# A change to a kernel

A Trainium2 kernel in raw Bass. Each change is traced through the code before it is run; then its result is given, and at the end why.

## The inputs

From the reference program:

~~~python
kernel_name = 'mk_adj_seq_d1_adj_r2_011d78'
_drawn_inputs = setup_inputs
def setup_inputs(seed: int=0):
    np.random.seed(seed)
    _w = jnp.asarray
    def _rec_inputs():
        import jax
        import jax.numpy as jnp
        _gk = jax.random.key(seed)
        x = -0.0005207 + 1.001 * jax.random.normal(jax.random.fold_in(_gk, 1), (8192, 128), jnp.float32)
        _a = jax.random.bernoulli(jax.random.fold_in(_gk, 2), 0.000488281, (8192, 8192))
        _a = jnp.logical_or(_a, jnp.swapaxes(_a, -1, -2))
        _a = jnp.logical_or(_a, jnp.eye(8192, dtype=bool))
        adj = _a.astype(jnp.int32)
        return (x, adj)
    x, adj = _rec_inputs()
    def _L0_gnn_setup():
        import jax, jax.numpy as jnp
        import numpy as np
        B, D = (4096, 128)
        EPS = 1e-05
        NEG_SLOPE = 0.2
        FILL_VAL = -1000000000.0
        def _layer_norm(x, gamma, beta):
            mu = jnp.mean(x, axis=-1, keepdims=True)
            var = jnp.mean(jnp.square(x - mu), axis=-1, keepdims=True)
            return (x - mu) * jax.lax.rsqrt(var + EPS) * gamma + beta
        key = jax.random.key(seed)
        ks = jax.random.split(key, 8)
        h = jax.random.normal(ks[0], (B, D), dtype=jnp.float32)
        adj = jax.random.randint(ks[1], (B, B), 0, 2, dtype=jnp.int32)
        W_w = jax.random.normal(ks[2], (D, D), dtype=jnp.float32) / np.sqrt(D)
        a1 = jax.random.normal(ks[3], (D,), dtype=jnp.float32) / np.sqrt(2 * D)
        a2 = jax.random.normal(ks[4], (D,), dtype=jnp.float32) / np.sqrt(2 * D)
        gamma = 1.0 + 0.02 * jax.random.normal(ks[5], (D,), dtype=jnp.float32)
        beta = 0.02 * jax.random.normal(ks[6], (D,), dtype=jnp.float32)
        return {'h': h, 'adj': adj, 'W_w': W_w, 'a1': a1, 'a2': a2, 'gamma': gamma, 'beta': beta}
    _L0_gnn_all = _L0_gnn_setup()
    _L0_gnn_in = {k: v for k, v in _L0_gnn_all.items() if k in ('W_w', 'a1', 'a2', 'gamma', 'beta')}
    del _L0_gnn_all
    return {'x': x, 'adj': adj, 'L0_gnn_W_w': _L0_gnn_in['W_w'], 'L0_gnn_a1': _L0_gnn_in['a1'], 'L0_gnn_a2': _L0_gnn_in['a2'], 'L0_gnn_gamma': _L0_gnn_in['gamma'], 'L0_gnn_beta': _L0_gnn_in['beta']}
def setup_inputs(seed=0):
    import zlib
    import numpy as np
    out = dict(_drawn_inputs(seed))
    spreads = {}
    factors = {}
    for name, (base, spread) in spreads.items():
        noise = np.random.default_rng([zlib.crc32(name.encode()), seed]).standard_normal(out[name].shape)
        drawn = base * np.exp(spread * noise) if base else spread * noise
        out[name] = jnp.asarray(drawn.astype(out[name].dtype))
    for name, factor in factors.items():
        out[name] = (out[name] * factor).astype(out[name].dtype)
    return out
~~~

## The kernel

This version passes the check below.

~~~python
from contextlib import ExitStack
from functools import partial
import concourse.bass as bass
from concourse import mybir
F32 = mybir.dt.float32
F32R = mybir.dt.float32r
BF16 = mybir.dt.bfloat16
I32 = mybir.dt.int32
U16 = mybir.dt.uint16
ALU = mybir.AluOpType
ACT = mybir.ActivationFunctionType
AX_X = mybir.AxisListType.X
RMAX = bass.bass_isa.ReduceOp.max
P = 128
N = 8192
D = 128
NB = N // P
SLOPE = 0.2
EPS = 1e-5
TINY = 1e-37
GB = 4
GI = GB * P
NG = N // GI
PAIR = 2
STEPS = NB // PAIR
CS = 4
CJ = CS * PAIR * P
BUFS = 4
BODY = CS * BUFS
BODIES = STEPS // BODY
SLOTS = 4
LOOK = SLOTS
DC = D + 2
TW = DC + D
DB = D + 1
CONV = 1
SPLIT = 256
XB = 8
XG = NB // XB
PER_BANK = 3
BANKS = (XB + PER_BANK - 1) // PER_BANK
PIECE = NB // 4
def gat_kernel(nc, x, adj, w, a1, a2, gamma, beta, out):
    ctx = ExitStack()
    with ctx:
        def sb(name, shape, dt=F32):
            return ctx.enter_context(nc.sbuf_tensor(name, shape, dt))
        def sem(name):
            return ctx.enter_context(nc.semaphore(name))
        adj_sb = sb("adj_sb", [P, BUFS, GB * CJ], I32)
        adj_bf = sb("adj_bf", [P, SLOTS, GB, PAIR * P], BF16)
        table = sb("table", [P, NB, TW], F32R)
        table_b = sb("table_b", [P, NB, DB], BF16)
        p_rows = sb("p_rows", [P, 2, GI])
        wgt = sb("wgt", [P, SLOTS, PAIR * GI])
        wgt_h = sb("wgt_h", [P, SLOTS, PAIR * GI], F32R)
        wgt_l = sb("wgt_l", [P, SLOTS, PAIR * GI], BF16)
        sums = sb("sums", [P, GB, TW])
        work = sb("work", [P, GB, D])
        x_res = sb("x_res", [P, GB, D])
        ident_bf = sb("ident_bf", [P, P], BF16)
        zeros = sb("zeros", [P, P], BF16)
        a_sb = sb("a_sb", [P, 2])
        gamma_sb = sb("gamma_sb", [P, D])
        beta_sb = sb("beta_sb", [P, D])
        top = sb("top", [P, 2])
        q_cols = sb("q_cols", [P, NB])
        g_cols = sb("g_cols", [P, NB])
        den = sb("den", [P, GB])
        rden = sb("rden", [P, GB])
        stats = sb("stats", [P, GB, 6])
        mean_sum = sb("mean_sum", [P, GB])
        mean_gap = sb("mean_gap", [P, GB])
        sq_sum = sb("sq_sum", [P, GB])
        var_eps = sb("var_eps", [P, GB])
        neg_mean = sb("neg_mean", [P, GB])
        rstd = sb("rstd", [P, GB])
        shift = sb("shift", [P, GB])
        minus_half = sb("minus_half", [P, GB])
        at_ps = ctx.enter_context(nc.psum_tensor("at_ps", [P, SLOTS, 512], F32))
        acc = ctx.enter_context(nc.psum_tensor("acc", [P, GB, 512], F32))
        p_dram = nc.dram_tensor("p_dram", [NB, P], F32, kind="Internal").ap()
        agg = sums[:, :, 0:D]
        spare = sums[:, :, :].rearrange("p b k -> p (b k)")
        w_sb, ident, p_t = spare[:, 0:D], spare[:, D:2 * D], spare[0:NB, 2 * D:2 * D + P]
        wt = spare[:, 3 * D:3 * D + DC]
        s_cols = spare[:, 4 * D + 2:4 * D + 2 + 2 * NB].rearrange("p (b o) -> p b o", o=2)
        gap = spare[:, 5 * D + 2:5 * D + 2 + NB]
        rise = spare[:, 5 * D + 2 + NB:5 * D + 2 + 2 * NB]
        p_cols = spare[:, 6 * D + 2:6 * D + 2 + NB]
        x_st = [wgt[:, u, :].rearrange("p (b k) -> p b k", b=XB) for u in range(2)]
        xt_sb = [wgt[:, 2 + u, :] for u in range(2)]
        xt_ps = [at_ps[:, 2 * u:2 * u + 2, :].rearrange("p a k -> p (a k)") for u in range(2)]
        misc = acc[:, BANKS, :]
        wh = adj_sb[:, 2:4, :].bitcast(F32).rearrange("p a (b k) -> p (a b) k", k=D)
        qh_all, ql_all = table[:, :, 0:D], table[:, :, DC:DC + D]
        w_loaded = sem("w_loaded")
        affine_loaded = sem("affine_loaded")
        x_loaded = [sem(f"x_loaded{u}") for u in range(2)]
        x_turned = sem("x_turned")
        xt_ready = sem("xt_ready")
        wh_ps = sem("wh_ps")
        wh_ready = sem("wh_ready")
        ident_zero = sem("ident_zero")
        consts_ready = sem("consts_ready")
        wt_ps = sem("wt_ps")
        wt_ready = sem("wt_ready")
        top_part = sem("top_part")
        top_ready = sem("top_ready")
        gap_ready = sem("gap_ready")
        factors_ready = sem("factors_ready")
        p_turned = sem("p_turned")
        p_t_ready = sem("p_t_ready")
        p_stored = sem("p_stored")
        p_loaded = sem("p_loaded")
        scaled = sem("scaled")
        qh_ready = sem("qh_ready")
        table_dve = sem("table_dve")
        table_pool = sem("table_pool")
        adj_loaded = [sem(f"adj_loaded{k}") for k in range(BUFS)]
        conv_act = sem("conv_act")
        conv_dve = sem("conv_dve")
        at_ready = sem("at_ready")
        e_ready = sem("e_ready")
        eh_ready = sem("eh_ready")
        el_dve = sem("el_dve")
        el_pool = sem("el_pool")
        used = sem("used")
        group_done = sem("group_done")
        acc_free = sem("acc_free")
        numer_ready = sem("numer_ready")
        den_ready = sem("den_ready")
        rden_ready = sem("rden_ready")
        agg_ready = sem("agg_ready")
        neg_ready = sem("neg_ready")
        elu_ready = sem("elu_ready")
        elu_sum = sem("elu_sum")
        x_res_loaded = sem("x_res_loaded")
        y_ready = sem("y_ready")
        stats_ready = sem("stats_ready")
        pair_ready = sem("pair_ready")
        moment_ready = sem("moment_ready")
        var_ready = sem("var_ready")
        rstd_ready = sem("rstd_ready")
        shift_ready = sem("shift_ready")
        norm_ready = sem("norm_ready")
        gamma_done = sem("gamma_done")
        out_ready = sem("out_ready")
        out_stored = sem("out_stored")
        def xacc_of(b):
            c = (b % PER_BANK) * DC
            return acc[:, b // PER_BANK, c:c + DC]
        def blocks_in(bank):
            return min(PER_BANK, XB - bank * PER_BANK)
        def rows_of(t, first, blocks):
            return t[bass.ds(first * P, blocks * P), :].rearrange("(b p) k -> p b k", p=P)
        def ahead_of(s):
            a = s + LOOK
            return (a // CS) % BUFS, a % CS, a // BODY
        def columns(t, buf, k, lo, hi):
            c = k * PAIR * P
            return t[:, buf, :].rearrange("p (b j) -> p b j", b=GB)[:, lo:hi, c:c + PAIR * P]
        block = ctx.enter_context(nc.Block())
        @block.sync
        def _(sp):
            def load_chunk(g, c, buf):
                src = adj[bass.ds(g * GI, GI), bass.ds(c * CJ, CJ)].rearrange("(b p) j -> p b j", p=P)
                sp.dma_start(adj_sb[:, buf, :].rearrange("p (b j) -> p b j", b=GB), src).then_inc(adj_loaded[buf], 16)
            def load_quad(g, quad):
                for k in range(BUFS):
                    sp.wait_ge(conv_act, g * STEPS + (quad * BUFS + k - BUFS + 1) * CS)
                    sp.wait_ge(conv_dve, g * STEPS + (quad * BUFS + k - BUFS + 1) * CS)
                    load_chunk(g, quad * BUFS + k, k)
            def load_p(g):
                row = p_dram[bass.ds(g * GB, GB), :].rearrange("(o b) p -> o (b p)", o=1)
                sp.dma_start(p_rows[:, bass.ds(g % 2, 1), :],
                             row.broadcast_to([P, GI])).then_inc(p_loaded, 16)
            def load_x(g):
                sp.wait_ge(y_ready, g * GB)
                sp.dma_start(x_res[:, :, :], rows_of(x, g * GB, GB)).then_inc(x_res_loaded, 16)
            def store(g):
                sp.wait_ge(out_ready, g * GB + GB)
                sp.dma_start(rows_of(out, g * GB, GB), work[:, :, :]).then_inc(out_stored, 16)
            sp.dma_start(w_sb[:, :], w).then_inc(w_loaded, 16)
            sp.dma_start(a_sb[:, 0:1], a1.rearrange("(k o) -> k o", o=1)).then_inc(w_loaded, 16)
            sp.dma_start(a_sb[:, 1:2], a2.rearrange("(k o) -> k o", o=1)).then_inc(w_loaded, 16)
            for u in range(2):
                sp.dma_start(x_st[u], rows_of(x, u * XB, XB)).then_inc(x_loaded[u], 16)
            with sp.Fori(1, XG // 2) as n:
                for u in range(2):
                    sp.wait_ge(x_turned, n * 2 + (u - 1))
                    sp.dma_start(x_st[u], rows_of(x, (n * 2 + u) * XB, XB)).then_inc(x_loaded[u], 16)
            sp.dma_start(gamma_sb[:, :], gamma.partition_broadcast(P)).then_inc(affine_loaded, 16)
            sp.dma_start(beta_sb[:, :], beta.partition_broadcast(P)).then_inc(affine_loaded, 16)
            load_chunk(0, 0, 0)
            load_chunk(0, 1, 1)
            sp.wait_ge(p_t_ready, 1)
            sp.dma_start(p_dram, p_t[:, :]).then_inc(p_stored, 16)
            sp.wait_ge(p_stored, 16)
            load_p(0)
            sp.wait_ge(table_dve, 5)
            sp.wait_ge(table_pool, 2)
            load_chunk(0, 2, 2)
            load_chunk(0, 3, 3)
            load_quad(0, 1)
            load_p(1)
            load_quad(1, 0)
            load_x(0)
            with sp.Fori(1, NG - 1) as g:
                load_quad(g, 1)
                sp.wait_ge(e_ready, g * STEPS)
                load_p(g + 1)
                load_quad(g + 1, 0)
                load_x(g)
                store(g - 1)
            load_quad(NG - 1, 1)
            load_x(NG - 1)
            store(NG - 2)
            store(NG - 1)
            sp.wait_ge(out_stored, 16 * NG + 16)
        @block.tensor
        def _(pe):
            def turn_tiles(slot):
                tile = at_ps[:, slot, :].bitcast(BF16)
                for k in range(PAIR):
                    for b in range(GB):
                        c = (k * GB + b) * P
                        mm = nc.tensor.transpose(tile[:, c:c + P], adj_bf[:, slot, b, k * P:(k + 1) * P], ident_bf[:, :])
                mm.then_inc(at_ready, 1)
            def multiply(step, j, slot):
                pe.wait_ge(eh_ready, step + 1)
                for k in range(PAIR):
                    row = table[:, bass.ds(j + k, 1), :].rearrange("p o k -> p (o k)")
                    for b in range(GB):
                        c = k * GI + b * P
                        nc.tensor.matmul(acc[:, b, 0:TW], wgt_h[:, slot, c:c + P], row,
                                         start=False, stop=False, skip_group_check=True)
                pe.wait_ge(el_dve, step + (SLOTS + 1))
                pe.wait_ge(el_pool, step + (SLOTS + 1))
                for k in range(PAIR):
                    row = table_b[:, bass.ds(j + k, 1), :].rearrange("p o k -> p (o k)")
                    for b in range(GB):
                        c = k * GI + b * P
                        mm = nc.tensor.matmul(acc[:, b, 0:DB], wgt_l[:, slot, c:c + P], row,
                                              start=False, stop=False, skip_group_check=True)
                mm.then_inc(used, 1)
            def turn_ahead(step, slot):
                pe.wait_ge(conv_act, step + (LOOK + 1))
                pe.wait_ge(conv_dve, step + (LOOK + 1))
                pe.wait_ge(e_ready, step + (LOOK - SLOTS + 1))
                turn_tiles(slot)
            def open_group(g):
                for b in range(GB):
                    pe.wait_ge(acc_free, g * GB + (b + 1))
                    nc.tensor.matmul(acc[:, b, 0:2], zeros[:, :], zeros[:, 0:2], start=True, stop=False,
                                     skip_group_check=True)
            def close_group():
                for b in range(GB):
                    mm = nc.tensor.matmul(acc[:, b, 0:2], zeros[:, :], zeros[:, 0:2], start=False, stop=True,
                                          skip_group_check=True)
                mm.then_inc(group_done, 1)
            def body_steps(g, body, ahead=BODY):
                for s in range(BODY):
                    step = g * STEPS + body * BODY + s
                    multiply(step, (body * BODY + s) * PAIR, s % SLOTS)
                    if s < ahead:
                        turn_ahead(step, s % SLOTS)
            pe.wait_ge(consts_ready, 4)
            pe.wait_ge(w_loaded, 16 * 3)
            nc.tensor.transpose(misc[:, 0:D], w_sb[:, :], ident[:, :])
            nc.tensor.matmul(misc[:, D:DC], w_sb[:, :], a_sb[:, :], start=True, stop=True).then_inc(wt_ps, 1)
            pe.wait_ge(wt_ready, 1)
            def turn_x(m, u, pair, first):
                pe.wait_ge(x_loaded[u], pair * 16 + 16)
                if not first:
                    pe.wait_ge(xt_ready, m - 1)
                for b in range(XB):
                    mm = nc.tensor.transpose(xt_ps[u][:, b * P:(b + 1) * P], x_st[u][:, b, :], ident[:, :])
                mm.then_inc(x_turned, 1)
            def project(m, u, first):
                pe.wait_ge(xt_ready, m + 1)
                if not first:
                    pe.wait_ge(wh_ready, m)
                for b in range(XB):
                    mm = nc.tensor.matmul(xacc_of(b), xt_sb[u][:, b * P:(b + 1) * P], wt[:, :], start=True, stop=True)
                mm.then_inc(wh_ps, 1)
            turn_x(0, 0, 0, True)
            turn_x(1, 1, 0, True)
            project(0, 0, True)
            project(1, 1, False)
            with pe.Fori(1, XG // 2) as n:
                turn_x(n * 2, 0, n, False)
                turn_x(n * 2 + 1, 1, n, False)
                project(n * 2, 0, False)
                project(n * 2 + 1, 1, False)
            pe.wait_ge(factors_ready, 3)
            nc.tensor.transpose(misc[0:NB, 0:P], p_cols[:, :], ident[:, :]).then_inc(p_turned, 1)
            for step in range(LOOK):
                if step == 0:
                    pe.wait_ge(xt_ready, XG)
                pe.wait_ge(conv_act, step + 1)
                pe.wait_ge(conv_dve, step + 1)
                turn_tiles(step)
            pe.wait_ge(table_dve, 5)
            pe.wait_ge(table_pool, 2)
            pe.wait_ge(wh_ready, XG)
            pe.wait_ge(p_t_ready, 1)
            with pe.Fori(0, NG - 1) as g:
                open_group(g)
                with pe.Fori(0, BODIES) as body:
                    body_steps(g, body)
                close_group()
            open_group(NG - 1)
            with pe.Fori(0, BODIES - 1) as body:
                body_steps(NG - 1, body)
            body_steps(NG - 1, BODIES - 1, BODY - LOOK)
            close_group()
        @block.scalar
        def _(act):
            def convert(step, buf, k, slot, first=False):
                if not first:
                    act.wait_ge(at_ready, step - (SLOTS - 1))
                nc.scalar.copy(adj_bf[:, slot, CONV:GB, :], columns(adj_sb, buf, k, CONV, GB)).then_inc(conv_act, 1)
            def convert_ahead(g, body, s):
                buf, k, use = ahead_of(s)
                if k == 0:
                    act.wait_ge(adj_loaded[buf], (g * BODIES + body) * 16 + (1 + use) * 16)
                convert(g * STEPS + body * BODY + (s + LOOK), buf, k, s % SLOTS)
            def high_part(step, slot):
                act.wait_ge(e_ready, step + 1)
                act.wait_ge(used, step + 1)
                nc.scalar.copy(wgt_h[:, slot, :], wgt[:, slot, :]).then_inc(eh_ready, 1)
            def take_sums(g):
                act.wait_ge(group_done, g + 1)
                for b in range(GB):
                    nc.scalar.copy(sums[:, b, :], acc[:, b, 0:TW]).then_inc(acc_free, 1)
            def divide(g, b):
                act.wait_ge(rden_ready, g + 1)
                act.wait_ge(numer_ready, g * GB + (b + 1))
                nc.scalar.activation(agg[:, b, :], agg[:, b, :], ACT.Copy, scale=rden[:, b:b + 1]).then_inc(agg_ready, 1)
            def negative(g):
                act.wait_ge(agg_ready, g * GB + GB)
                act.wait_ge(out_stored, g * 16 + 16)
                nc.scalar.activation(work[:, :, :], agg[:, :, :], ACT.Relu, scale=-1.0).then_inc(neg_ready, 1)
            def exponential(g):
                act.wait_ge(neg_ready, g + 1)
                nc.scalar.activation(work[:, :, :], work[:, :, :], ACT.Exp, scale=-1.0).then_inc(elu_ready, 1)
            def positive(g):
                nc.scalar.activation(agg[:, :, :], agg[:, :, :], ACT.Relu).then_inc(elu_ready, 1)
            def normalise(g, b):
                act.wait_ge(shift_ready, g + 1)
                nc.scalar.activation(work[:, b, :], agg[:, b, :], ACT.Identity, scale=rstd[:, b:b + 1],
                                     bias=shift[:, b:b + 1]).then_inc(norm_ready, 1)
            finals = {0: [take_sums], 9: [negative], 11: [exponential], 13: [positive]}
            for b in range(GB):
                finals[4 + b] = [partial(divide, b=b)]
                finals[25 + b] = [partial(normalise, b=b)]
            act.wait_ge(wt_ps, 1)
            nc.scalar.copy(wt[:, :], misc[:, 0:DC]).then_inc(wt_ready, 1)
            def copy_xt(m, u, first):
                act.wait_ge(x_turned, m + 1)
                if not first:
                    act.wait_ge(wh_ps, m - 1)
                nc.scalar.copy(xt_sb[u], xt_ps[u]).then_inc(xt_ready, 1)
            copy_xt(0, 0, True)
            copy_xt(1, 1, True)
            with act.Fori(1, XG // 2) as n:
                for u in range(2):
                    copy_xt(n * 2 + u, u, False)
            act.wait_ge(gap_ready, 2)
            nc.scalar.activation(p_cols[:, :], rise[:, :], ACT.Exp, scale=SLOPE - 1.0).then_inc(factors_ready, 1)
            nc.scalar.activation(q_cols[:, :], gap[:, :], ACT.Exp, scale=SLOPE).then_inc(factors_ready, 1)
            nc.scalar.activation(g_cols[:, :], gap[:, :], ACT.Exp, scale=1.0 - SLOPE).then_inc(factors_ready, 1)
            act.wait_ge(factors_ready, 2)
            nc.scalar.copy(table[:, :, D:D + 1], q_cols[:, :].rearrange("p (b o) -> p b o", o=1)).then_inc(qh_ready, 1)
            act.wait_ge(p_turned, 1)
            nc.scalar.copy(p_t[:, :], misc[0:NB, 0:P]).then_inc(p_t_ready, 1)
            for n in range(NB // PIECE):
                act.wait_ge(scaled, n + 1)
                nc.scalar.copy(qh_all[:, n * PIECE:(n + 1) * PIECE, :],
                               wh[:, n * PIECE:(n + 1) * PIECE, :]).then_inc(qh_ready, 1)
            def steps(g, body, last=None, ahead=BODY):
                for s in range(BODY):
                    if s < ahead:
                        convert_ahead(g, body, s)
                    high_part(g * STEPS + body * BODY + s, s % SLOTS)
                    if last is not None:
                        for final in finals.get(body * BODY + s, []):
                            final(last)
            act.wait_ge(adj_loaded[0], 16)
            for k in range(LOOK):
                convert(k, 0, k, k, first=True)
            with act.Fori(0, BODIES) as body:
                steps(0, body)
            with act.Fori(1, NG - 1) as g:
                for body in range(BODIES):
                    steps(g, body, g - 1)
            steps(NG - 1, 0, NG - 2)
            steps(NG - 1, BODIES - 1, NG - 2, ahead=BODY - LOOK)
            for s in sorted(finals):
                for final in finals[s]:
                    final(NG - 1)
        @block.vector
        def _(dve):
            def convert(step, buf, k, slot, first=False):
                if not first:
                    dve.wait_ge(at_ready, step - (SLOTS - 1))
                nc.vector.tensor_copy(adj_bf[:, slot, 0:CONV, :], columns(adj_sb, buf, k, 0, CONV)).then_inc(conv_dve, 1)
            def convert_ahead(g, body, s):
                buf, k, use = ahead_of(s)
                if k == 0:
                    dve.wait_ge(adj_loaded[buf], (g * BODIES + body) * 16 + (1 + use) * 16)
                convert(g * STEPS + body * BODY + (s + LOOK), buf, k, s % SLOTS)
            def weights(g, step, j, slot):
                dve.wait_ge(at_ready, step + 1)
                dve.wait_ge(el_dve, step + 1)
                dve.wait_ge(el_pool, step + 1)
                for k in range(PAIR):
                    ins = nc.vector.scalar_tensor_tensor(
                        out=wgt[:, slot, k * GI:(k + 1) * GI],
                        in0=p_rows[:, bass.ds(g % 2, 1), :].rearrange("p o i -> p (o i)"),
                        scalar=g_cols[:, bass.ds(j + k, 1)],
                        in1=at_ps[:, slot, :].bitcast(U16)[:, k * GI:(k + 1) * GI],
                        op0=ALU.max, op1=ALU.min)
                ins.then_inc(e_ready, 1)
            def low_part(step, slot):
                dve.wait_ge(eh_ready, step + 1)
                nc.vector.tensor_tensor(wgt_l[:, slot, 0:SPLIT], wgt[:, slot, 0:SPLIT],
                                        wgt_h[:, slot, 0:SPLIT].bitcast(F32), ALU.subtract).then_inc(el_dve, 1)
            def invert(g):
                dve.wait_ge(acc_free, g * GB + 2 * GB)
                nc.vector.scalar_tensor_tensor(out=den[:, :], in0=sums[:, :, D:D + 1].rearrange("p b o -> p (b o)"),
                                               scalar=TINY, in1=sums[:, :, D + 1:DC].rearrange("p b o -> p (b o)"),
                                               op0=ALU.max, op1=ALU.add).then_inc(den_ready, 1)
                dve.wait_ge(den_ready, g + 1)
                nc.vector.reciprocal(rden[:, :], den[:, :]).then_inc(rden_ready, 1)
            def numerator(g, b):
                nc.vector.tensor_tensor(agg[:, b, :], agg[:, b, :], sums[:, b, DC:TW], ALU.add).then_inc(numer_ready, 1)
            def join_elu(g, b):
                dve.wait_ge(elu_ready, g * 2 + 2)
                nc.vector.scalar_tensor_tensor(out=agg[:, b, :], in0=work[:, b, :], scalar=-1.0, in1=agg[:, b, :],
                                               op0=ALU.add, op1=ALU.add).then_inc(elu_sum, 1)
            def residual(g, b):
                dve.wait_ge(elu_sum, g * GB + (b + 1))
                dve.wait_ge(x_res_loaded, g * 16 + 16)
                nc.vector.tensor_tensor(agg[:, b, :], agg[:, b, :], x_res[:, b, :], ALU.add).then_inc(y_ready, 1)
            def statistics(g, b):
                dve.wait_ge(y_ready, g * GB + (b + 1))
                nc.vector.bn_stats(stats[:, b, :], agg[:, b, :]).then_inc(stats_ready, 1)
            def moments(g):
                def stat(k):
                    return stats[:, :, k:k + 1].rearrange("p b o -> p (b o)")
                dve.wait_ge(stats_ready, g * GB + GB)
                nc.vector.tensor_tensor(mean_sum[:, :], stat(1), stat(4), ALU.add).then_inc(pair_ready, 1)
                nc.vector.tensor_tensor(mean_gap[:, :], stat(1), stat(4), ALU.subtract).then_inc(pair_ready, 1)
                nc.vector.tensor_tensor(sq_sum[:, :], stat(2), stat(5), ALU.add).then_inc(pair_ready, 1)
            def moments_end(g):
                dve.wait_ge(pair_ready, g * 3 + 3)
                nc.vector.tensor_scalar(neg_mean[:, :], mean_sum[:, :], -0.5, None, ALU.mult).then_inc(moment_ready, 1)
                nc.vector.tensor_scalar(sq_sum[:, :], sq_sum[:, :], 1.0 / D, EPS, ALU.mult,
                                        ALU.add).then_inc(moment_ready, 1)
                nc.vector.tensor_tensor(mean_gap[:, :], mean_gap[:, :], mean_gap[:, :],
                                        ALU.mult).then_inc(moment_ready, 1)
                dve.wait_ge(moment_ready, g * 3 + 3)
                nc.vector.scalar_tensor_tensor(out=var_eps[:, :], in0=mean_gap[:, :], scalar=0.25, in1=sq_sum[:, :],
                                               op0=ALU.mult, op1=ALU.add).then_inc(var_ready, 1)
            finals = {s: [] for s in range(STEPS)}
            finals[2].append(invert)
            for b in range(GB):
                finals[3 + b].append(partial(numerator, b=b))
                finals[14 + b].append(partial(join_elu, b=b))
                finals[15 + b].append(partial(residual, b=b))
                finals[19 + b].append(partial(statistics, b=b))
            finals[23].append(moments)
            finals[24].append(moments_end)
            def take_wh(m):
                dve.wait_ge(wh_ps, m + 1)
                for r in range(BANKS):
                    k = blocks_in(r)
                    src = acc[:, r, 0:k * DC].rearrange("p (b k) -> p b k", k=DC)
                    nc.vector.tensor_copy(wh[:, bass.ds(m * XB + r * PER_BANK, k), :], src[:, :, 0:D])
                    last = nc.vector.tensor_copy(s_cols[:, bass.ds(m * XB + r * PER_BANK, k), :], src[:, :, D:DC])
                last.then_inc(wh_ready, 1)
            with dve.Fori(0, XG) as m:
                take_wh(m)
            dve.wait_ge(wh_ready, XG)
            s_j = s_cols[:, :, 1:2].rearrange("p b o -> p (b o)")
            s_i = s_cols[:, :, 0:1].rearrange("p b o -> p (b o)")
            nc.vector.reduce_max(top[:, 0:1], s_j, AX_X).then_inc(top_part, 1)
            dve.wait_ge(top_ready, 1)
            nc.vector.tensor_scalar(rise[:, :], s_i, top[:, 1:2], 0.0, ALU.add, ALU.max).then_inc(gap_ready, 1)
            nc.vector.tensor_scalar(gap[:, :], s_j, top[:, 1:2], None, ALU.subtract).then_inc(gap_ready, 1)
            dve.wait_ge(factors_ready, 2)
            for n in range(NB // PIECE):
                lo, hi = n * PIECE, (n + 1) * PIECE
                q_wide = q_cols[:, lo:hi].rearrange("p (b o) -> p b o", o=1).broadcast_to([P, PIECE, D])
                nc.vector.tensor_tensor(wh[:, lo:hi, :], wh[:, lo:hi, :], q_wide, ALU.mult).then_inc(scaled, 1)
            dve.wait_ge(qh_ready, 1)
            nc.vector.tensor_tensor(table[:, :, D + 1:DC], q_cols[:, :].rearrange("p (b o) -> p b o", o=1),
                                    table[:, :, D:D + 1].bitcast(F32), ALU.subtract).then_inc(table_dve, 1)
            nc.vector.tensor_copy(table_b[:, :, D:DB], q_cols[:, :].rearrange("p (b o) -> p b o", o=1)).then_inc(table_dve, 1)
            dve.wait_ge(scaled, NB // PIECE)
            nc.vector.tensor_copy(table_b[:, :, 0:D], wh).then_inc(table_dve, 1)
            for n in range(2):
                dve.wait_ge(qh_ready, n + 2)
                nc.vector.tensor_tensor(ql_all[:, n * PIECE:(n + 1) * PIECE, :], wh[:, n * PIECE:(n + 1) * PIECE, :],
                                        qh_all[:, n * PIECE:(n + 1) * PIECE, :].bitcast(F32),
                                        ALU.subtract).then_inc(table_dve, 1)
            def steps(g, body, first=0, last=None, ahead=BODY):
                for s in range(first, BODY):
                    step = g * STEPS + body * BODY + s
                    if last is not None and body == 0 and s == 0:
                        dve.wait_ge(p_loaded, g * 16 + 16)
                    if s < ahead:
                        convert_ahead(g, body, s)
                    weights(g, step, (body * BODY + s) * PAIR, s % SLOTS)
                    low_part(step - 1, (s - 1) % SLOTS)
                    if last is not None:
                        for final in finals.get(body * BODY + s, []):
                            final(last)
            dve.wait_ge(adj_loaded[0], 16)
            for k in range(LOOK):
                convert(k, 0, k, k, first=True)
            dve.wait_ge(factors_ready, 3)
            dve.wait_ge(p_loaded, 16)
            convert_ahead(0, 0, 0)
            weights(0, 0, 0, 0)
            steps(0, 0, first=1)
            with dve.Fori(1, BODIES) as body:
                steps(0, body)
            with dve.Fori(1, NG - 1) as g:
                for body in range(BODIES):
                    steps(g, body, last=g - 1)
            steps(NG - 1, 0, last=NG - 2)
            steps(NG - 1, BODIES - 1, last=NG - 2, ahead=BODY - LOOK)
            low_part(NG * STEPS - 1, (NG * STEPS - 1) % SLOTS)
            for s in sorted(finals):
                for final in finals[s]:
                    final(NG - 1)
        @block.gpsimd
        def _(pool):
            def low_part(step, slot):
                pool.wait_ge(eh_ready, step + 1)
                nc.gpsimd.tensor_tensor(wgt_l[:, slot, SPLIT:PAIR * GI], wgt[:, slot, SPLIT:PAIR * GI],
                                        wgt_h[:, slot, SPLIT:PAIR * GI].bitcast(F32), ALU.subtract).then_inc(el_pool, 1)
            def deviation(g):
                pool.wait_ge(var_ready, g + 1)
                nc.gpsimd.tensor_tensor(rstd[:, :], var_eps[:, :], minus_half[:, :], ALU.pow).then_inc(rstd_ready, 1)
                pool.wait_ge(rstd_ready, g + 1)
                nc.gpsimd.tensor_tensor(shift[:, :], neg_mean[:, :], rstd[:, :], ALU.mult).then_inc(shift_ready, 1)
            def times_gamma(g, b):
                pool.wait_ge(norm_ready, g * GB + (b + 1))
                nc.gpsimd.tensor_tensor(work[:, b, :], work[:, b, :], gamma_sb[:, :], ALU.mult).then_inc(gamma_done, 1)
            def plus_beta(g, b):
                pool.wait_ge(gamma_done, g * GB + (b + 1))
                nc.gpsimd.tensor_tensor(work[:, b, :], work[:, b, :], beta_sb[:, :], ALU.add).then_inc(out_ready, 1)
            finals = {s: [] for s in range(STEPS)}
            finals[24].append(deviation)
            for b in range(GB):
                finals[26 + b].append(partial(times_gamma, b=b))
                finals[28 + b].append(partial(plus_beta, b=b))
            nc.gpsimd.memset(ident[:, :], 0.0).then_inc(ident_zero, 1)
            pool.wait_ge(ident_zero, 1)
            nc.gpsimd.affine_select(out=ident[:, :], in_=ident[:, :], compare_op=ALU.not_equal, fill=1.0, base=0,
                                    pattern=[[-1, P]], channel_multiplier=1).then_inc(consts_ready, 1)
            pool.wait_ge(consts_ready, 1)
            nc.gpsimd.tensor_copy(ident_bf[:, :], ident[:, :]).then_inc(consts_ready, 1)
            nc.gpsimd.memset(zeros[:, :], 0.0).then_inc(consts_ready, 1)
            nc.gpsimd.memset(minus_half[:, :], -0.5).then_inc(consts_ready, 1)
            pool.sem_inc(el_dve, SLOTS)
            pool.sem_inc(el_pool, SLOTS)
            pool.sem_inc(used, SLOTS)
            pool.sem_inc(acc_free, GB)
            pool.sem_inc(out_stored, 16)
            pool.wait_ge(top_part, 1)
            nc.gpsimd.partition_all_reduce(top[:, 1:2], top[:, 0:1], P, RMAX).then_inc(top_ready, 1)
            for n in range(2, 4):
                pool.wait_ge(qh_ready, n + 2)
                nc.gpsimd.tensor_tensor(ql_all[:, n * PIECE:(n + 1) * PIECE, :], wh[:, n * PIECE:(n + 1) * PIECE, :],
                                        qh_all[:, n * PIECE:(n + 1) * PIECE, :].bitcast(F32),
                                        ALU.subtract).then_inc(table_pool, 1)
            def steps(g, body, last=None):
                for s in range(BODY):
                    low_part(g * STEPS + body * BODY + s, s % SLOTS)
                    if last is not None:
                        for final in finals.get(body * BODY + s, []):
                            final(last)
            pool.wait_ge(affine_loaded, 16 * 2)
            with pool.Fori(0, BODIES) as body:
                steps(0, body)
            with pool.Fori(1, NG) as g:
                for body in range(BODIES):
                    steps(g, body, last=g - 1)
            for s in sorted(finals):
                for final in finals[s]:
                    final(NG - 1)
_INS = ["x", "adj", "L0_gnn_W_w", "L0_gnn_a1", "L0_gnn_a2", "L0_gnn_gamma", "L0_gnn_beta"]
_OUT = ((N, D), "float32")
def kernel(**inputs):
    import numpy as _np
    import concourse.bacc as _bacc
    from concourse import mybir as _mybir
    from concourse.bass_utils import run_bass_kernel_spmd as _run
    nc = _bacc.Bacc("TRN2", target_bir_lowering=False, num_devices=1)
    arrays, args = {}, []
    for name in _INS:
        a = _np.ascontiguousarray(inputs[name])
        arrays[f"in_{name}"] = a
        args.append(nc.dram_tensor(f"in_{name}", a.shape, _mybir.dt.from_np(a.dtype), kind="ExternalInput").ap())
    shape, dtype = _OUT
    out = nc.dram_tensor("out", shape, _mybir.dt.from_np(_np.dtype(dtype)), kind="ExternalOutput").ap()
    gat_kernel(nc, *args, out)
    return _run(nc, [arrays], core_ids=[0]).results[0]["out"]
~~~

## The check

Each version is built for the chip and then run in the instruction-level simulator with its race detector on. The run must end, and the outputs must be finite and agree with the reference within bounds. A version can fail by a data race, a semaphore race, a deadlock, NaN or inf, wrong values, a read of memory that it has not written, or a refusal by the build. The simulator fills memory that was never written with NaN and refuses most reads of bytes that still belong to an earlier tile.

## Change 1, to the kernel above

~~~diff
--- before.py
+++ after.py
@@ -33,7 +33,9 @@
 DC = D + 2
 TW = DC + D
 DB = D + 1
-CONV = 1
+TWO = 2
+LEAD = 5
+CONV = 64
 SPLIT = 256
 XB = 8
 XG = NB // XB
@@ -48,7 +50,7 @@
         def sem(name):
             return ctx.enter_context(nc.semaphore(name))
         adj_sb = sb("adj_sb", [P, BUFS, GB * CJ], I32)
-        adj_bf = sb("adj_bf", [P, SLOTS, GB, PAIR * P], BF16)
+        adj_bf = sb("adj_bf", [P, SLOTS // TWO, GB, TWO * PAIR * P], BF16)
         table = sb("table", [P, NB, TW], F32R)
         table_b = sb("table_b", [P, NB, DB], BF16)
         p_rows = sb("p_rows", [P, 2, GI])
@@ -155,11 +157,13 @@
         def rows_of(t, first, blocks):
             return t[bass.ds(first * P, blocks * P), :].rearrange("(b p) k -> p b k", p=P)
         def ahead_of(s):
-            a = s + LOOK
+            a = s + LEAD
             return (a // CS) % BUFS, a % CS, a // BODY
-        def columns(t, buf, k, lo, hi):
+        def slots_of(a):
+            return adj_bf[:, (a // TWO) % (SLOTS // TWO), :, :]
+        def columns(buf, k):
             c = k * PAIR * P
-            return t[:, buf, :].rearrange("p (b j) -> p b j", b=GB)[:, lo:hi, c:c + PAIR * P]
+            return adj_sb[:, buf, :].rearrange("p (b j) -> p b j", b=GB)[:, :, c:c + TWO * PAIR * P]
         block = ctx.enter_context(nc.Block())
         @block.sync
         def _(sp):
@@ -168,8 +172,8 @@
                 sp.dma_start(adj_sb[:, buf, :].rearrange("p (b j) -> p b j", b=GB), src).then_inc(adj_loaded[buf], 16)
             def load_quad(g, quad):
                 for k in range(BUFS):
-                    sp.wait_ge(conv_act, g * STEPS + (quad * BUFS + k - BUFS + 1) * CS)
-                    sp.wait_ge(conv_dve, g * STEPS + (quad * BUFS + k - BUFS + 1) * CS)
+                    sp.wait_ge(conv_act, g * (STEPS // TWO) + (quad * BUFS + k - BUFS + 1) * (CS // TWO))
+                    sp.wait_ge(conv_dve, g * (STEPS // TWO) + (quad * BUFS + k - BUFS + 1) * (CS // TWO))
                     load_chunk(g, quad * BUFS + k, k)
             def load_p(g):
                 row = p_dram[bass.ds(g * GB, GB), :].rearrange("(o b) p -> o (b p)", o=1)
@@ -220,12 +224,13 @@
             sp.wait_ge(out_stored, 16 * NG + 16)
         @block.tensor
         def _(pe):
-            def turn_tiles(slot):
-                tile = at_ps[:, slot, :].bitcast(BF16)
+            def turn_tiles(a):
+                tile = at_ps[:, a % SLOTS, :].bitcast(BF16)
                 for k in range(PAIR):
                     for b in range(GB):
                         c = (k * GB + b) * P
-                        mm = nc.tensor.transpose(tile[:, c:c + P], adj_bf[:, slot, b, k * P:(k + 1) * P], ident_bf[:, :])
+                        j = (a % TWO * PAIR + k) * P
+                        mm = nc.tensor.transpose(tile[:, c:c + P], slots_of(a)[:, b, j:j + P], ident_bf[:, :])
                 mm.then_inc(at_ready, 1)
             def multiply(step, j, slot):
                 pe.wait_ge(eh_ready, step + 1)
@@ -244,11 +249,14 @@
                         mm = nc.tensor.matmul(acc[:, b, 0:DB], wgt_l[:, slot, c:c + P], row,
                                               start=False, stop=False, skip_group_check=True)
                 mm.then_inc(used, 1)
-            def turn_ahead(step, slot):
-                pe.wait_ge(conv_act, step + (LOOK + 1))
-                pe.wait_ge(conv_dve, step + (LOOK + 1))
-                pe.wait_ge(e_ready, step + (LOOK - SLOTS + 1))
-                turn_tiles(slot)
+            def turn_ahead(g, body, s):
+                a = s + LOOK
+                if a % TWO == 0:
+                    twos = g * (STEPS // TWO) + body * (BODY // TWO)
+                    pe.wait_ge(conv_act, twos + (a // TWO + 1))
+                    pe.wait_ge(conv_dve, twos + (a // TWO + 1))
+                pe.wait_ge(e_ready, g * STEPS + body * BODY + (a - SLOTS + 1))
+                turn_tiles(a)
             def open_group(g):
                 for b in range(GB):
                     pe.wait_ge(acc_free, g * GB + (b + 1))
@@ -264,7 +272,7 @@
                     step = g * STEPS + body * BODY + s
                     multiply(step, (body * BODY + s) * PAIR, s % SLOTS)
                     if s < ahead:
-                        turn_ahead(step, s % SLOTS)
+                        turn_ahead(g, body, s)
             pe.wait_ge(consts_ready, 4)
             pe.wait_ge(w_loaded, 16 * 3)
             nc.tensor.transpose(misc[:, 0:D], w_sb[:, :], ident[:, :])
@@ -298,8 +306,8 @@
             for step in range(LOOK):
                 if step == 0:
                     pe.wait_ge(xt_ready, XG)
-                pe.wait_ge(conv_act, step + 1)
-                pe.wait_ge(conv_dve, step + 1)
+                pe.wait_ge(conv_act, step // TWO + 1)
+                pe.wait_ge(conv_dve, step // TWO + 1)
                 turn_tiles(step)
             pe.wait_ge(table_dve, 5)
             pe.wait_ge(table_pool, 2)
@@ -317,15 +325,20 @@
             close_group()
         @block.scalar
         def _(act):
-            def convert(step, buf, k, slot, first=False):
-                if not first:
-                    act.wait_ge(at_ready, step - (SLOTS - 1))
-                nc.scalar.copy(adj_bf[:, slot, CONV:GB, :], columns(adj_sb, buf, k, CONV, GB)).then_inc(conv_act, 1)
+            def convert(step, buf, k, a):
+                if step is not None:
+                    act.wait_ge(at_ready, step + (TWO - SLOTS))
+                nc.scalar.copy(slots_of(a)[:, :, CONV:TWO * PAIR * P], columns(buf, k)[:, :, CONV:TWO * PAIR * P]).then_inc(conv_act, 1)
             def convert_ahead(g, body, s):
                 buf, k, use = ahead_of(s)
                 if k == 0:
                     act.wait_ge(adj_loaded[buf], (g * BODIES + body) * 16 + (1 + use) * 16)
-                convert(g * STEPS + body * BODY + (s + LOOK), buf, k, s % SLOTS)
+                convert(g * STEPS + body * BODY + (s + LEAD), buf, k, s + LEAD)
+            def convert_first():
+                for a in range(0, LEAD, TWO):
+                    if a % CS == 0:
+                        act.wait_ge(adj_loaded[a // CS], 16)
+                    convert(None if a < SLOTS else a, a // CS, a % CS, a)
             def high_part(step, slot):
                 act.wait_ge(e_ready, step + 1)
                 act.wait_ge(used, step + 1)
@@ -381,36 +394,39 @@
                                wh[:, n * PIECE:(n + 1) * PIECE, :]).then_inc(qh_ready, 1)
             def steps(g, body, last=None, ahead=BODY):
                 for s in range(BODY):
-                    if s < ahead:
+                    if (s + LEAD) % TWO == 0 and s < ahead:
                         convert_ahead(g, body, s)
                     high_part(g * STEPS + body * BODY + s, s % SLOTS)
                     if last is not None:
                         for final in finals.get(body * BODY + s, []):
                             final(last)
-            act.wait_ge(adj_loaded[0], 16)
-            for k in range(LOOK):
-                convert(k, 0, k, k, first=True)
+            convert_first()
             with act.Fori(0, BODIES) as body:
                 steps(0, body)
             with act.Fori(1, NG - 1) as g:
                 for body in range(BODIES):
                     steps(g, body, g - 1)
             steps(NG - 1, 0, NG - 2)
-            steps(NG - 1, BODIES - 1, NG - 2, ahead=BODY - LOOK)
+            steps(NG - 1, BODIES - 1, NG - 2, ahead=BODY - LEAD)
             for s in sorted(finals):
                 for final in finals[s]:
                     final(NG - 1)
         @block.vector
         def _(dve):
-            def convert(step, buf, k, slot, first=False):
-                if not first:
-                    dve.wait_ge(at_ready, step - (SLOTS - 1))
-                nc.vector.tensor_copy(adj_bf[:, slot, 0:CONV, :], columns(adj_sb, buf, k, 0, CONV)).then_inc(conv_dve, 1)
+            def convert(step, buf, k, a):
+                if step is not None:
+                    dve.wait_ge(at_ready, step + (TWO - SLOTS))
+                nc.vector.tensor_copy(slots_of(a)[:, :, 0:CONV], columns(buf, k)[:, :, 0:CONV]).then_inc(conv_dve, 1)
             def convert_ahead(g, body, s):
                 buf, k, use = ahead_of(s)
                 if k == 0:
                     dve.wait_ge(adj_loaded[buf], (g * BODIES + body) * 16 + (1 + use) * 16)
-                convert(g * STEPS + body * BODY + (s + LOOK), buf, k, s % SLOTS)
+                convert(g * STEPS + body * BODY + (s + LEAD), buf, k, s + LEAD)
+            def convert_first():
+                for a in range(0, LEAD, TWO):
+                    if a % CS == 0:
+                        dve.wait_ge(adj_loaded[a // CS], 16)
+                    convert(None if a < SLOTS else a, a // CS, a % CS, a)
             def weights(g, step, j, slot):
                 dve.wait_ge(at_ready, step + 1)
                 dve.wait_ge(el_dve, step + 1)
@@ -511,16 +527,14 @@
                     step = g * STEPS + body * BODY + s
                     if last is not None and body == 0 and s == 0:
                         dve.wait_ge(p_loaded, g * 16 + 16)
-                    if s < ahead:
+                    if (s + LEAD) % TWO == 0 and s < ahead:
                         convert_ahead(g, body, s)
                     weights(g, step, (body * BODY + s) * PAIR, s % SLOTS)
                     low_part(step - 1, (s - 1) % SLOTS)
                     if last is not None:
                         for final in finals.get(body * BODY + s, []):
                             final(last)
-            dve.wait_ge(adj_loaded[0], 16)
-            for k in range(LOOK):
-                convert(k, 0, k, k, first=True)
+            convert_first()
             dve.wait_ge(factors_ready, 3)
             dve.wait_ge(p_loaded, 16)
             convert_ahead(0, 0, 0)
@@ -532,7 +546,7 @@
                 for body in range(BODIES):
                     steps(g, body, last=g - 1)
             steps(NG - 1, 0, last=NG - 2)
-            steps(NG - 1, BODIES - 1, last=NG - 2, ahead=BODY - LOOK)
+            steps(NG - 1, BODIES - 1, last=NG - 2, ahead=BODY - LEAD)
             low_part(NG * STEPS - 1, (NG * STEPS - 1) % SLOTS)
             for s in sorted(finals):
                 for final in finals[s]:
~~~

### Trace

1. The diff in order.
- Constants: `TWO = 2`, `LEAD = 5`. `CONV` becomes 64, now a column split instead of a block split.
- `adj_bf`: from `[P, 4, 4, 256]` to `[P, 2, 4, 512]` BF16.
- `ahead_of` uses `LEAD`. `slots_of(a)` picks a half of `adj_bf`. `columns(buf, k)` gives 512 columns of all four blocks.
- sync `load_quad`: thresholds on `conv_act`/`conv_dve` are in pairs of steps.
- tensor: `turn_tiles(a)`, `turn_ahead(g, body, s)` and the prologue wait on pair counts.
- scalar and vector: `convert`, `convert_ahead` and a new `convert_first`. Conversion runs only at odd `s`, and the last `ahead` is `BODY - LEAD`.
- vector prologue: the old loop is replaced by `convert_first()`. The context line `convert_ahead(0, 0, 0)` stays.

2. Space and operands. `adj_bf` holds 4096 elements per partition in both shapes, so space is unchanged. ACT writes `[:, :, 64:512]` from `columns(...)[:, :, 64:512]`, which is [128, 4, 448]. DVE writes [128, 4, 64]. Both read I32 SBUF and write BF16 SBUF, as the old copies did. With even steps `k` is 0 or 2, so columns 0..511 or 512..1023 of a 1024-wide block row are read, in bounds. The shapes close.

3. Tile addressing. For a=4, `slots_of` gives (4//2)%2 = 0 and j = 0 or 128. For a=5 the half is 0 and j = 256 or 384. For a=6 the half is 1. The tile goes to PSUM slot `a % SLOTS`, guarded by `e_ready` ≥ a-3 (a=4 gives 1, so weights of step 0 have read slot 0). This matches the old guard.

4. Overwriting `adj_bf`: can a conversion overwrite tiles not yet turned? Pair a replaces tiles a-4 and a-3, and waits `at_ready` ≥ a-2. For a=4 that is 2, meaning tiles 0 and 1 are done. For a=6 it is 4. `act.wait_ge(at_ready, step + (TWO - SLOTS))` closes this.

5. Could the pair scheme deadlock? A conversion at s needs tile s+2, turned after multiply(s-2). That multiply needs `eh_ready` s-1 and the low parts of step s-2. ACT's high_part(s-2) and DVE's low_part(s-2), issued in iteration s-1, come before the conversion in iteration s. In the prologue, a=4 needs `at_ready` 2 from the PE, whose tiles 0 and 1 need, of the conversions, only the first on each engine. It also needs `adj_loaded[1]` 16 from `load_chunk(0, 1, 1)`, issued early. No cycle is found.

6. Chunk waits. At s=3, a=8 uses buffer 2 and waits for 16. At s=11, a=16 uses buffer 0 and waits for 32. At s=15, a=20 uses buffer 1 and waits for 32. In the last body `ahead` is 11, so the last conversion is s=9 (a=14), covering tiles 14 and 15. The PE's last turn is s=11 (a=15). The ends agree.

7. ACT counts. `convert_first` does a=0, 2, 4, giving `conv_act` = 3. Then s=1 (a=6) makes 4, and s=3 (a=8) makes 5. `turn_ahead` for a=6 asks for 4. Sync's refill of buffer 1 asks for (4+1-4+1)*2 = 4, which is a=6, the last reader of chunk 1. The ACT side is consistent.

8. DVE counts. `convert_first()` also does a=0, 2, 4, giving 3. Then the prologue runs `convert_ahead(0, 0, 0)`, outside the parity test of `steps`. Is it harmless? `ahead_of(0)` gives a=5: buffer 1, k=1, use 0. It calls `convert(5, 1, 1, 5)`, waits `at_ready` ≥ 3 (met by the PE's four prologue tiles), and copies columns 256..319 of chunk 1 into `slots_of(5)[:, :, 0:64]`. That is half 0, columns 0..63, where a=4 has just put columns 0..63 of chunk 1. It also raises `conv_dve` to 4. This is an extra conversion.

9. Effect on values. Tile 4 is turned after `e_ready` ≥ 1, and weights(0) follows the extra copy on the strict-FIFO DVE queue, so the PE sees the overwritten bytes. For rows 0..511, columns 1024..1087 receive the adjacency of columns 1280..1343. With about nine edges per row, roughly 6% of those rows lose an edge and as many gain a false one. That is a finite error in group 0, large for the affected rows.

10. Effect on ordering, PE side. `conv_dve` now runs one ahead, so the wait for a=6 (≥ 4) no longer covers DVE's a=6 copy, which brings 5. But `turn_ahead` for a=6 also waits `e_ready` ≥ 3. The DVE issues the a=6 copy before weights(1) and weights(2), and its queue is FIFO, so that line still orders it.

11. Effect on ordering, sync side. The refill of buffer 1 waits `conv_dve` ≥ 4 and `conv_act` ≥ 4. The extra copy supplies the fourth DVE increment, while DVE's a=6 copy, which reads columns 512..575 of each block row in buffer 1, is the fifth. Does the ACT wait order it indirectly? ACT's a=6 copy follows high_part(0), which waits `e_ready` ≥ 1, the increment of weights(0). DVE's a=6 copy is issued after weights(0), and both wait only on `at_ready` ≥ 4. Nothing carries completion of DVE's a=6 copy to sync. So `load_chunk(0, 5, 1)` writes `adj_sb[:, 1]` unordered with that read. The same one-count slip recurs on later refills: buffer 2 needs 6, while DVE's a=10 copy now brings 7.

12. How likely is a visible overlap? DVE's copy is short and ACT's longer, so the bytes may survive in time, but the missing order is present on every schedule. A detector that checks ordering meets it in group 0, before any output is compared.

13. Weighing: the leftover prologue call gives two faults. The unordered refill of `adj_sb` against the DVE conversion is met first, during the run. The wrong adjacency for tile 4 appears only in the final comparison. The forecast is a data race, with wrong values as the alternative should the detector see no conflict.

Verdict before the run: it fails with a data race (chance of passing: 3 in 100).

### Result

The version failed with a data race.

~~~text
RaceCondition: Single-core race (core 0)
WRITE(adj_bf) without proper synchronization with prior op WRITE(adj_bf) which is DVE instruction #63, but this WRITE is only synchronized with DVE instructions through #62.
Prior Instruction I-3106 : DVE TensorCopy wait:S[at_ready]>=2 out=[dt.bfloat16@adj_bf_set:[[4096, 128], [512, 4], [1, 64]]] in=[dt.int32@adj_sb_set+4096:[[16384, 128], [1024, 4], [1, 64]]]  update:S[conv_dve]++1
Current Instruction I-3110 : DVE TensorCopy wait:S[at_ready]>=3 out=[dt.bfloat16@adj_bf_set:[[4096, 128], [512, 4], [1, 64]]] in=[dt.int32@adj_sb_set+4352:[[16384, 128], [1024, 4], [1, 64]]]  update:S[conv_dve]++1
~~~

## Trying a fix

Step 8 found it: the leftover `convert_ahead(0, 0, 0)`. I-3106 is the a=4 copy (offset 4096, `at_ready` >= 2); I-3110 is the extra a=5 copy (offset 4352, `at_ready` >= 3), rewriting the same bytes without waiting for DVE instruction #63. The repair must drop that call.

~~~diff
--- before.py
+++ after.py
@@ -538,5 +538,4 @@
             dve.wait_ge(factors_ready, 3)
             dve.wait_ge(p_loaded, 16)
-            convert_ahead(0, 0, 0)
             weights(0, 0, 0, 0)
             steps(0, 0, first=1)
~~~

Without the call the DVE converts a=0, 2, 4 and then a=6 at s=1, as ACT does, so both counters reach 16 per group. Buffer 1's refill at 4 then covers the a=6 read, and tile 4 keeps its own columns. The a=8 copy waits for tiles 4 and 5 before reusing half 0. The remaining risk is a wait cycle from the deeper `at_ready` thresholds, which the early stop hid; tracing the group boundaries finds none. Chance of passing: 92 in 100.

The patched version passed the check.

The pass confirms that the leftover call was the fault and that no wait cycle lay behind it in the simulator; the patched version was not run on a chip. The patch cures the fault by deleting the stray write and its stray increment. It adds no wait and gives up no part of the pair scheme. The refill conflict of step 11 was never reported; with the call gone, its slipped count is gone too.

## Why change 1 failed

The deciding rule comes from the message: for the checker, issue order on the Vector engine does not order two writes of the same SBUF bytes. A wait or an explicit drain has to bring the first write's completion back to the engine.

Before the change a wait did. The call converted step 4 into slot 0 after `at_ready` ≥ 1, and tile 0 had itself waited for the copy that first filled that slot.

A chip could be harmed too, by the code (not run): if the copies land in issue order, tile 4 carries adjacency from the wrong columns; in either order the extra increment can let a refill of `adj_sb` pass early. The Trainium skill's Vector page shows stale same-engine reads without a wait; that is a read after a write, where this is a write after a write.

The trace in hindsight. Step 8 decided it: it found the leftover call and its target, the bytes "where a=4 has just put" its columns. It asked only "Is it harmless?" for counts and values, and not what orders the two writes.

Step 13 is false: "The unordered refill of `adj_sb` against the DVE conversion is met first"; the reported pair is the two `adj_bf` writes. "two faults" should be three. Step 12's "A detector that checks ordering meets it in group 0" did not come about either: the run stopped at the prologue's extra copy, and no refill conflict was reported. The forecast of a data race was right in kind, for another pair.

Step 9's "strict-FIFO DVE queue, so the PE sees the overwritten bytes" rests on issue order, which the checker does not accept between the two copies; which bytes land last was not run. Step 11's refill race recounts correctly and was not reached by a run. The pass settles the pair scheme in the simulator.

To carry over. When a conversion loop changes from every step to every second step, check each call that stands outside the loop's parity test: its target half, its wait, and the extra count it adds. Ask what wait or explicit drain orders two writes of the same SBUF bytes even when one engine issues both.
